# A change to a kernel

A Trainium2 kernel in raw Bass. Each change is traced through the code before it is run; then its result is given, and at the end why.

## The inputs

From the reference program:

~~~python
kernel_name = 'mk_adj_ffn_d2_adj_r2_04e87b'
~~~

The reference program's inputs, by name, type and shape:

~~~text
x: float32 [8, 1024, 128]
adj: int32 [8, 1024, 1024]
L0_gnn_W: float32 [128, 128]
L0_gnn_a: float32 [256, 1]
L0_ffn_gamma: float32 [128]
L0_ffn_beta: float32 [128]
L0_ffn_Wr: float32 [128, 8]
L0_ffn_br: float32 [8]
L0_ffn_W1: float32 [8, 128, 256]
L0_ffn_b1: float32 [8, 256]
L0_ffn_W2: float32 [8, 256, 128]
L0_ffn_b2: float32 [8, 128]
L1_gnn_W: float32 [128, 128]
L1_gnn_a: float32 [32]
L1_ffn_Wr: float32 [128, 8]
L1_ffn_br: float32 [8]
L1_ffn_ln_g: float32 [8, 128]
L1_ffn_ln_b: float32 [8, 128]
L1_ffn_W1: float32 [8, 128, 512]
L1_ffn_b1: float32 [8, 512]
L1_ffn_W2: float32 [8, 512, 128]
L1_ffn_b2: float32 [8, 128]
~~~

## The kernel

This version passes the check below. Parts that the changes do not touch are left out, as marked.

~~~python
import concourse.bass as bass
from concourse import mybir
from contextlib import ExitStack
P = 128
B, N, D = 8, 1024, 128
NT = N // P
HALF = N // 2
EPS = 1e-5
FP32, FP32R, BF16 = mybir.dt.float32, mybir.dt.float32r, mybir.dt.bfloat16
FP8, I32, U32 = mybir.dt.float8e4, mybir.dt.int32, mybir.dt.uint32
ALU = mybir.AluOpType
ACT = mybir.ActivationFunctionType
AX = mybir.AxisListType
def wait(eng, s, v):
    if not isinstance(v, int) or v > 0:
        eng.wait_ge(s, v)
# ... lines 17 to 20 left out
RW = 144
TB = 256
TT = TB // P
NB = B * N * 2 // TB + 7
ES = B * N + TB
DUMMY = 8 * ES
ROWS = DUMMY + TB
# ... lines 28 to 31 left out
MOST = B * N // TB
# ... lines 33 to 36 left out
assert all((2 * N * c - E * (TB - 1) + TB - 1) // TB >= b + n for c, b, n in zip(PLACED[:2], BEGIN, BLOCKS))
# ... lines 38 to 40 left out
def router(nc, sb, sem, K, L, px, Wr, br, W1, b1, W2, b2, gamma, beta, RB, ex, padt, G, over, tb):
    last = L == 1
# ... lines 43 to 45 left out
    x_sb, ident, tab = K["x"], K["ident"], K["tab"]
    rows_d, pk_d = K["xs_dram"], K["pk_dram"][L]
    S = lambda n: sem(f"r{L}_{n}")
    T = lambda n, s, d: sb(f"r{L}_{n}", s, d)
# ... lines 50 to 52 left out
    betw = None if last else T("betw", [P, P], FP32)
    row = T("row", [P, RB, 2, NT, RW], FP32)
    stats = T("stats", [P, NT, 6], FP32)
    mv = T("mv", [P, NT, 2], FP32)
# ... lines 57 to 62 left out
    XTf = T("XTf", [P, N], FP32)
# ... lines 64 to 94 left out
    s_st, s_mv, s_v, s_vr, s_pwi, s_rs, s_nb = S("st"), S("mv"), S("v"), S("vr"), S("pwi"), S("rs"), S("nb")
# ... lines 96 to 101 left out
    def sp_setup(sp):
        sp.dma_start(wr[:, :], Wr).then_inc(s_w, 16)
        sp.dma_start(brb[:, :], br.rearrange("(o e) -> o e", o=1).to_broadcast([P, E])).then_inc(s_w, 16)
        with nc.allow_non_contiguous_dma(reason="small"):
            if not last:
# ... lines 107 to 110 left out
            for v, col in ((gamma, HB), (beta, HB + 1)):
                if last:
# ... lines 113 to 156 left out
    def pool_scatter(pool, c, k, t0=0, t1=NT):
# ... lines 158 to 161 left out
        for t in range(t0, t1):
            pool.indirect_dma_start(rows_d, bass.IndirectOffsetOnAxis(ap=pos[:, c % 2, k, t:t + 1], axis=0),
                                    row[:, c % RB, k, t, :], None, bounds_check=ROWS - 1, oob_is_err=False).then_inc(s_sc[c % RB], 16)
    def dve_setup(dve):
        dve.memset(ohb[:, :, :], 0.0).then_inc(s_k, 1)
        dve.memset(row[:, :, :, :, D:RW], 0.0).then_inc(s_k, 1)
# ... lines 168 to 170 left out
        dve.tensor_scalar(firsts[:, :], blki[:, :], float(TB), float(TB), ALU.mult, ALU.add).then_inc(s_k, 1)
# ... lines 172 to 175 left out
        if last:
# ... lines 177 to 183 left out
    def dve_biases(dve):
        if not last:
            dve.wait_ge(s_brp, 1)
            dve.tensor_tensor(brb[:, :], brb[:, :], px[1][:, 0:E], ALU.add).then_inc(s_br, 1)
            dve.wait_ge(s_br, 1)
    def dve_statistics(dve, c):
        xt = lambda t: x_sb[:, c * NT + t, :]
        for t in range(NT):
            ins = dve.bn_stats(stats[:, t, :], xt(t))
        ins.then_inc(s_st, 1)
        hold(dve, (s_st, c + 1), (s_nb, c))
        for t in range(NT):
            ins = dve.bn_aggr(mv[:, t, :], stats[:, t, :])
# ... lines 197 to 199 left out
        dve.tensor_scalar(pwi[:, 0, :], mv[:, :, 1], 1.0 + EPS, EPS * EPS, ALU.mult, ALU.add).then_inc(s_v, 1)
        dve.tensor_scalar(vr[:, 0, :], mv[:, :, 1], EPS, None, ALU.add).then_inc(s_v, 1)
# ... lines 202 to 205 left out
    def dve_shift(dve, c):
        dve.wait_ge(s_rs, c + 1)
        wait(dve, s_xl, 2 * (c - 1))
        dve.scalar_tensor_tensor(nb[:, c % 2, :], mv[:, :, 0], -1.0, pwo[:, c % 2, 0, :], ALU.mult, ALU.mult).then_inc(s_nb, 1)
    def dve_choose(dve, c):
# ... lines 211 to 215 left out
        if last:
            dve.tensor_tensor(lg[:, :, :], lgr[:, :, :], wide(pwo[:, c % 2, 1, :]), ALU.mult).then_inc(s_lgu, 1)
            dve.wait_ge(s_lgu, c + 1)
            dve.tensor_tensor(lg[:, :, :], lg[:, :, :], biases, ALU.add).then_inc(s_r, 1)
        else:
            dve.tensor_tensor(lg[:, :, :], lgr[:, :, :], biases, ALU.add).then_inc(s_lgu, 1)
# ... lines 222 to 224 left out
        for k in range(2):
# ... lines 226 to 230 left out
            dve.scalar_tensor_tensor(cand[:, k, :, :], cand[:, k, :, :], -float(E), io, ALU.mult, ALU.add).then_inc(s_r, 1)
# ... lines 232 to 236 left out
            if k == 0:
                dve.scalar_tensor_tensor(lg2[:, :, :], oh[:, 0, :, :], -3.0e38, lg[:, :, :], ALU.mult, ALU.add).then_inc(s_oh, 1)
# ... lines 239 to 242 left out
        dve.tensor_tensor(ohb[:, 0:NT, :], oh[:, 0, :, :], oh[:, 1, :, :], ALU.add).then_inc(s_oh, 1)
    def dve_place(dve, c):
# ... lines 245 to 248 left out
        dve.tensor_copy(row[:, q, :, :, D].bitcast(I32), ids[:, :, :]).then_inc(s_meta, 1)
        dve.wait_ge(s_e, c + 1)
        dve.tensor_scalar(wgt[:, 2, :], wgt[:, 1, :], 1.0, None, ALU.add).then_inc(s_t, 1)
        dve.wait_ge(s_t, 5 * c + 1)
        dve.reciprocal(row[:, q, 0, :, D + 1], wgt[:, 2, :]).then_inc(s_meta, 1)
        dve.wait_ge(s_meta, 3 * c + 2)
        dve.tensor_tensor(row[:, q, 1, :, D + 1], wgt[:, 1, :], row[:, q, 0, :, D + 1], ALU.mult).then_inc(s_meta, 1)
        dve.tensor_scalar(ids[:, :, :], ids[:, :, :], float(2 * N), None, ALU.add).then_inc(s_t, 1)
        dve.wait_ge(s_pf, c + 1)
        dve.tensor_tensor(pall[:, :, :], pfs[:, 0:NT, :], run[:, :].unsqueeze(1).to_broadcast([P, NT, E]), ALU.add).then_inc(s_t, 1)
        dve.wait_ge(s_t, 5 * c + 3)
        dve.tensor_tensor(run[:, :], run[:, :], pfs[:, NT, :], ALU.add).then_inc(s_t, 1)
# ... lines 261 to 264 left out
        dve.tensor_reduce(posf[:, :, :], pk[:, :, :, :], AX.X, ALU.add).then_inc(s_r, 1)
        dve.wait_ge(s_r, c * NR + 12)
        dve.tensor_copy(pos[:, v, :, :], posf[:, :, :]).then_inc(s_pos, 1)
    def dve_table(dve, n):
# ... lines 269 to 276 left out
        dve.scalar_tensor_tensor(cnt[:, :], run[:, :], float(TB - 1 if most else 0), run0[:, :], ALU.add, ALU.subtract).then_inc(s_q, 1)
# ... lines 278 to 286 left out
        dve.scalar_tensor_tensor(jump[:, :], jump[:, :], float(ES // TB), nbk[:, 0:E - 1], ALU.add, ALU.subtract).then_inc(s_q, 1)
# ... lines 288 to 301 left out
        dve.scalar_tensor_tensor(start, b, taken[:, 0:1], start, ALU.add, ALU.add).then_inc(s_u, 1)
# ... lines 303 to 308 left out
        if not most:
            dve.tensor_tensor(cbi[:, :], cbi[:, :], nbk[:, :], ALU.subtract).then_inc(s_u, 1)
            dve.wait_ge(s_u, 5 * n + 2)
            dve.tensor_scalar(cbi[:, :], cbi[:, :], -1.0, float(k), ALU.mult, ALU.add).then_inc(s_u, 1)
# ... lines 313 to 315 left out
            dve.tensor_tensor(taken[:, :], taken[:, :], cbi[:, :], ALU.add).then_inc(s_u, 1)
            dve.wait_ge(s_u, 5 * n + 5)
    def pe_setup(pe):
        if not last:
# ... lines 320 to 323 left out
    def pe_transpose(pe, c, g):
# ... lines 325 to 327 left out
        else:
            wait(pe, s_pf, c)
            if c == 0 and not last:
                pe.wait_ge(s_br, 1)
        for t in range(4):
            ins = pe.transpose(px[g][:, t * P:(t + 1) * P], row[:, c % RB, 0, g * 4 + t, 0:D], ident[:, :])
# ... lines 334 to 345 left out
    def act_normalise(act, c):
# ... lines 347 to 349 left out
        for t in range(NT):
            ins = act.activation(row[:, q, 0, t, 0:D], x_sb[:, c * NT + t, :], ACT.Identity, scale=pwo[:, v, 0, t:t + 1], bias=nb[:, v, t:t + 1])
            if t % 4 == 3:
                ins.then_inc(s_xl, 1)
    def act_copy(act, c):
        q = c % RB
        act.wait_ge(s_xl, c * 2 + 2)
        act.activation(row[:, q, 1, :, 0:D], row[:, q, 0, :, 0:D], ACT.Copy).then_inc(s_dup, 1)
# ... lines 358 to 369 left out
    R.sp_setup, R.sp_params, R.sp_packed, R.sp_placed, R.sp_pads, R.sp_padded = sp_setup, sp_params, sp_packed, sp_placed, sp_pads, sp_padded
    R.pool_setup, R.pool_roots, R.pool_gate, R.pool_scatter = pool_setup, pool_roots, pool_gate, pool_scatter
    R.dve_setup, R.dve_biases, R.dve_statistics, R.dve_shift, R.dve_choose, R.dve_place, R.dve_table = dve_setup, dve_biases, dve_statistics, dve_shift, dve_choose, dve_place, dve_table
    R.pe_setup, R.pe_transpose, R.pe_logits, R.pe_prefix = pe_setup, pe_transpose, pe_logits, pe_prefix
    R.act_normalise, R.act_copy, R.act_evacuate, R.act_logits, R.act_prefix = act_normalise, act_copy, act_evacuate, act_logits, act_prefix
    R.row = row
    R.s_k, R.s_br, R.s_lgr, R.s_exd, R.s_pf = s_k, s_br, s_lgr, s_exd, s_pf
    return R
def expert_blocks(nc, sem, K, L, layer, R, mem, banks, WB):
    H = layer[2].shape[2]
    HB = H // P
    EX = HB + 2 + D
    NM = NB * HB
    AHEAD, SKEW = 3, 3
    last = L == 1
    x_sb, ident, tab = K["x"], K["ident"], K["tab"]
    rows_d, y_d, pk_d = K["xs_dram"], K["y_dram"], K["pk_dram"][L]
    S = lambda n: sem(f"f{L}_{n}")
    Xb, wp, w1h, w1l, XTf, XTh, XTl, g, yt, ys = (mem[n] for n in "Xb wp w1h w1l XTf XTh XTl g yt ys".split())
    w1 = [w[:, 0:H] for w in wp]
    w2 = [w[:, H:H + HB * D].rearrange("p (k d) -> p k d", d=D) for w in wp]
    ex = [w[:, H + HB * D:H + HB * D + EX] for w in wp]
    yb = mem.get("yb")
    hps = [b[:, 0:TB] for b in banks[0:3]]
    ops = [b[:, 0:TT * D].rearrange("p (r d) -> p r d", d=D) for b in banks[3:5]]
    xps = banks[5][:, 0:TB]
    s_X = [S(f"X{i}") for i in range(XB)]
    s_W = [S(f"W{i}") for i in range(WB)]
    s_xp, s_XT, s_XTl, s_wh, s_wl = S("xp"), S("XT"), S("XTl"), S("wh"), S("wl")
# ... lines 399 to 404 stand in the diff
    def sp_load(sp, i):
        e = sp.value_load(tab[0:1, 0, i:i + 1], min_val=0, max_val=E - 1)
        first = sp.value_load(tab[0:1, 1, i:i + 1], min_val=0, max_val=DUMMY)
        if i >= XB:
            sp.wait_ge(s_ys[(i - XB) % YB], 16 * TT * ((i - XB) // YB + 1))
        sp.dma_start(Xb[:, i % XB, :, :], rows_d[bass.ds(first, TB), :].rearrange("(p r) w -> p r w", r=TT)).then_inc(s_X[i % XB], 16)
        if i >= WB:
            sp.wait_ge(s_yt, i - WB + 1)
        sp.dma_start(wp[i % WB], pk_d[bass.ds(e, 1), :, :].rearrange("o p w -> (o p) w")).then_inc(s_W[i % WB], 16)
# ... lines 414 to 419 stand in the diff
    def act_finish(act):
        for b in range(B):
            act.wait_ge(s_add, 2 * b + 2)
            act.dma_start(K["out"][:, b, :, :], x_sb[:, b * NT:(b + 1) * NT, :]).then_inc(s_o, 16)
        act.wait_ge(s_o, 16 * B)
    def pool_blocks(pool, between):
        for i in range(NB):
            pool.wait_ge(s_ysc, i + 1)
            for r in range(TT):
                pool.indirect_dma_start(y_d.rearrange("n k d -> (n k) d"), bass.IndirectOffsetOnAxis(ap=Xb[:, i % XB, r, D:D + 1].bitcast(U32), axis=0),
                                        ys[:, i % YB, r, :], None, bounds_check=2 * B * N - 1, oob_is_err=False).then_inc(s_ys[i % YB], 16)
            between(i)
    def dve_blocks(dve, between):
        def split_x(i):
            dve.wait_ge(s_XT, 2 * i + 2)
            wait(dve, s_h, (i - 3) * HB)
            dve.tensor_tensor(XTl[:, i % 4, :], XTf[:, i % 2, :], XTh[:, i % 4, :], ALU.subtract).then_inc(s_XTl, 1)
        def split_w(i):
            dve.wait_ge(s_wh, i + 1)
            dve.tensor_tensor(w1l[:, i % 4, :], w1[i % WB], w1h[:, i % 4, :], ALU.subtract).then_inc(s_wl, 1)
        def gate_block(i):
            dve.wait_ge(s_y, (i + 1) * HB)
            b2b = ex[i % WB][:, HB + 2:EX].unsqueeze(1).to_broadcast([P, TT, D])
            wait(dve, s_ysc, i - 1)
            dve.tensor_tensor(yt[:, i % 2, :, :], ops[i % 2][:, :, :], b2b, ALU.add).then_inc(s_yt, 1)
            dve.wait_ge(s_yt, i + 1)
            wait(dve, s_ys[i % YB], 16 * TT * (i // YB))
            dve.tensor_tensor(ys[:, i % YB, :, :], yt[:, i % 2, :, :], Xb[:, i % XB, :, D + 1:D + 2].to_broadcast([P, TT, D]), ALU.mult).then_inc(s_ysc, 1)
        for i in range(AHEAD):
            split_w(i)
            split_x(i)
        for i in range(NB):
            if i + AHEAD < NB:
                split_x(i + AHEAD)
                split_w(i + AHEAD)
            if i:
                gate_block(i - 1)
# ... lines 457 to 462 stand in the diff
            dve.tensor_tensor(xb, xb, yb[:, b % 4, :, 0, :], ALU.add).then_inc(s_add, 1)
            dve.wait_ge(s_add, 2 * b + 1)
            dve.tensor_tensor(xb, xb, yb[:, b % 4, :, 1, :], ALU.add).then_inc(s_add, 1)
    def pe_blocks(pe, before, between):
        def transpose_block(i):
            pe.wait_ge(s_X[i % XB], 16 * (i // XB + 1))
            wait(pe, s_XT, 2 * i)
            for r in range(TT):
                ins = pe.transpose(xps[:, r * P:(r + 1) * P], Xb[:, i % XB, r, 0:D], ident[:, :])
            ins.then_inc(s_xp, 1)
        def hidden(m):
            i, k = m // HB, m % HB
            t, sl = i % 4, slice(k * P, (k + 1) * P)
            if k == 0:
                pe.wait_ge(s_wl, i + 1)
                pe.wait_ge(s_XTl, i + 1)
            wait(pe, s_g, m - 2)
            pe.matmul(hps[m % 3], w1h[:, t, sl], XTh[:, t, :], start=True, stop=False)
            pe.matmul(hps[m % 3], w1h[:, t, sl], XTl[:, t, :], start=False, stop=False)
            pe.matmul(hps[m % 3], w1l[:, t, sl], XTh[:, t, :], start=False, stop=True).then_inc(s_h, 1)
        def outputs(m):
            i, k = m // HB, m % HB
            pe.wait_ge(s_g, m + 1)
            if k == 0:
                wait(pe, s_yt, i - 1)
# ... lines 488 to 529 left out
    F.sp_load, F.sp_finish, F.pool_blocks, F.dve_blocks, F.dve_finish = sp_load, sp_finish, pool_blocks, dve_blocks, dve_finish
    F.pe_blocks, F.act_blocks, F.act_finish = pe_blocks, act_blocks, act_finish
    return F
def place(area, start, shape, dtype=FP32):
    n = 1
    for v in shape:
        n *= v
    words = n * {FP32: 4, FP32R: 4, I32: 4, BF16: 2, FP8: 1}[dtype] // 4
    flat = area[:, start:start + words]
    if dtype != FP32:
        flat = flat.bitcast(dtype)
    names = "abcdef"[:len(shape)]
    return flat.rearrange(f"p ({' '.join(names)}) -> p {' '.join(names)}", **dict(zip(names, shape))), start + words
# ... lines 543 to 546 left out
def block_memory(early, late, rounded, H, WB):
    HB = H // P
    mem = {}
    mem["over"], n = place(early, 0, [E, MOST])
    mem["G"], n = place(early, n, [MOST, E - 1])
    mem["tb"], n = place(early, n, [3, MOST])
    mem["Xb"], n = place(early, n, [XB, TT, RW])
    mem["wp"] = []
    for i in range(WB):
        w, n = place(early, n, [H + HB * D + HB + 2 + D])
        mem["wp"].append(w)
    mem.update(rounded)
    mem["XTf"], n = place(late, 0, [2, TB])
    mem["g"], n = place(late, n, [6, TB])
    mem["yt"], n = place(late, n, [2, TT, D])
    mem["padt"], n = place(late, n, [TT, RW])
    return mem, n
def phase_gat0(nc, sb, pb, sem, K, x_dram, adj, W, a, layer, matrices):
    x_sb, mask_dram = K["x"], K["mask_dram"]
    early, spare = sb("early", [P, 12288], FP32), sb("spare", [P, 2 * NT * N // 4], FP32)
    with nc.sbuf_tensor("late", [P, 2 * NT * HALF], FP32) as late:
        pass
    rounded, rest = reuse(sb, 2 * NT * HALF, layer[2].shape[2])
    raw, n = place(early, 0, [NT, N], I32)
    clip, n = place(early, n, [NT, N], BF16)
    mask0, _ = place(spare, 0, [2, NT, N], FP8)
    mask1 = sb("mask1", [P, 2, NT, HALF], FP8)
    xl = sb("xl", [P, NT, D], FP32)
    xT = sb("xT", [P, N], FP32)
    V = sb("V", [P, 2, NT, D + 1], FP32)
    Pt, _ = place(late, 0, [2, NT, HALF])
    u = sb("u", [P, 2, N], FP32)
    stats = sb("stats", [P, NT, 6], FP32)
    mv = sb("mv", [P, NT, 2], FP32)
# ... lines 581 to 599 left out
    ident, identb = K["ident"], K["identb"]
# ... lines 601 to 607 left out
    WB = 8
    mem, _ = block_memory(early, rest, rounded, layer[2].shape[2], WB)
    mem["ys"], _ = place(spare, 0, [YB, TT, D])
    R = router(nc, sb, sem, K, 0, sbc, *layer, RB=2,
# ... lines 612 to 614 left out
    F = expert_blocks(nc, sem, K, 0, layer, R, mem, banks, WB)
# ... lines 616 to 621 left out
    s_stat, s_m, s_var, s_rstd, s_xl = sem("g0_stat"), sem("g0_m"), sem("g0_var"), sem("g0_rstd"), sem("g0_xl")
# ... lines 623 to 638 left out
    with nc.Block() as block:
        @block.sync
        def _(sp):
# ... lines 642 to 645 left out
            sp.dma_start(x_sb[:, 0:NT, :], x_v[:, 0, :, :]).then_inc(s_x0, 16)
# ... lines 647 to 650 left out
            sp.dma_start(x_sb[:, NT:B * NT, :].rearrange("p (b t) d -> p b t d", t=NT), x_v[:, 1:B, :, :]).then_inc(s_xr, 16)
            R.sp_setup(sp)
            def pack(L):
                W1, W2 = matrices[L]
                H, pk_d = W1.shape[2], K["pk_dram"][L]
# ... lines 656 to 675 left out
            for i in range(NB):
# ... lines 677 to 682 left out
                F.sp_load(sp, i)
            for hf in range(2):
                sp.wait_ge(s_mst[hf], B * 16)
            F.sp_finish(sp)
        @block.gpsimd
        def _(pool):
# ... lines 689 to 692 left out
            def deviation(c):
                pool.wait_ge(s_var, c + 1)
                pool.tensor_tensor(rstd[:, :, :], mv[:, :, 1:2], powc[:, :, :], ALU.pow).then_inc(s_rstd, 1)
# ... lines 696 to 736 left out
            F.pool_blocks(pool, between)
        @block.vector
        def _(dve):
# ... lines 740 to 752 left out
            def moments(c):
                xt = lambda t: x_sb[:, bass.ds(c * NT + t, 1), :].rearrange("p o d -> p (o d)")
                for t in range(NT):
                    ins = dve.bn_stats(stats[:, t, :], xt(t))
                ins.then_inc(s_stat, 1)
                hold(dve, (s_stat, c + 1))
                for t in range(NT):
                    ins = dve.bn_aggr(mv[:, t, :], stats[:, t, :])
                ins.then_inc(s_m, 1)
                dve.wait_ge(s_m, c + 1)
                dve.tensor_scalar(mv[:, :, 1:2], mv[:, :, 1:2], EPS, None, ALU.add).then_inc(s_var, 1)
            def normalise(c):
                xt = lambda t: x_sb[:, bass.ds(c * NT + t, 1), :].rearrange("p o d -> p (o d)")
                dve.wait_ge(s_rstd, c + 1)
                wait(dve, s_xp, c * 2)
                for t in range(NT):
                    ins = dve.tensor_scalar(xl[:, t, :], xt(t), mv[:, t, 0:1], rstd[:, t, :], ALU.subtract, ALU.mult)
# ... lines 770 to 788 left out
            def finish(b, s, g):
# ... lines 790 to 794 left out
                dve.scalar_tensor_tensor(den[:, t0:t0 + n], lone[:, t0:t0 + n], float(N), d, ALU.mult, ALU.add).then_inc(s_den, 1)
# ... lines 796 to 799 left out
            def update(b, s):
                dve.wait_ge(s_rd, b * 6 + 6)
                dve.wait_ge(s_hsum, b + 1)
                for t in range(NT):
                    dve.wait_ge(s_att, b * NT + t + 1)
                    ins = dve.scalar_tensor_tensor(att[:, s, t, :], hsum[:, s, :], lr[:, s, t:t + 1], att[:, s, t, :], ALU.mult, ALU.add)
# ... lines 806 to 808 left out
                xb = x_sb[:, bass.ds(b * NT, NT), :].rearrange("p t d -> p (t d)")
                dve.scalar_tensor_tensor(xb, att[:, s, :, :].rearrange("p t d -> p (t d)"), 0.0, xb, ALU.max, ALU.add).then_inc(s_up, 1)
            def update_negative(b):
                xb = x_sb[:, bass.ds(b * NT, NT), :].rearrange("p t d -> p (t d)")
                dve.wait_ge(s_e, b + 1)
                dve.wait_ge(s_up, b * 2 + 1)
                dve.scalar_tensor_tensor(xb, neg[:, :, :].rearrange("p t d -> p (t d)"), -1.0, xb, ALU.add, ALU.add).then_inc(s_up, 1)
# ... lines 816 to 869 left out
                    clip_adj(1, 0)
                if b == LAST - 1:
                    R.dve_table(dve, 0)
            steps(step)
            def between(i):
                if i == 0:
                    update(B - 1, LAST % 2)
                if i == 2:
                    update_negative(B - 1)
                if i == 3:
                    dve.wait_ge(s_up, 2 * B)
                    R.dve_statistics(dve, B - 1)
                if i == 4:
                    R.dve_choose(dve, B - 2)
                if i == 6:
                    R.dve_shift(dve, B - 1)
                if i == 7:
                    R.dve_place(dve, B - 2)
                if i == 8:
                    R.dve_table(dve, 1)
                if i == 12:
                    R.dve_choose(dve, B - 1)
                if i == 16:
                    R.dve_place(dve, B - 1)
                if i == 17:
                    R.dve_table(dve, 2)
            hold(dve, (s_out, B * NT))
            F.dve_blocks(dve, between)
        @block.tensor
        def _(pe):
            pe.wait_ge(s_w, 48)
            pe.transpose(misc[:, 0:P], Wext[:, 0:D], ident[:, :]).then_inc(s_wt, 1)
            pe.wait_ge(s_dv, 1)
            pe.matmul(out[0][:, 0:2], WT[:, :], a2[:, :], start=True, stop=True).then_inc(s_wt, 1)
            pe.wait_ge(s_dv, 3)
            pe.wait_ge(s_setup, 3)
            def attend(b, s, t):
                pe.wait_ge(s_Pt[t // 4], b + 1)
                g = t // 3
                wait(pe, s_att, (b - 1) * NT + sum(HG[g]))
                c0 = (t - HG[g][0]) * (D + 1)
                for j in range(NT):
                    ins = pe.matmul(out[g][:, c0:c0 + D + 1], Pt[:, t // 4, j, (t % 4) * P:(t % 4 + 1) * P], V[:, s, j, :],
                                    start=(j == 0), stop=(j == NT - 1))
                ins.then_inc(s_out, 1)
            def transpose_adj(c, t):
                pe.wait_ge(s_clip, c * NT + t + 1)
                wait(pe, s_mask, c * NT + t - 1)
                for j in range(NT):
                    ins = pe.transpose(adjT[t % 2][:, j, :], clip[:, t, :].rearrange("p (q j) -> p j q", j=NT)[:, j, :], identb[:, :])
                ins.then_inc(s_adjT[t % 2], 1)
            def project(c, f, part):
                if part < 2:
                    g = part
                    if g == 0:
                        wait(pe, s_hsum, c)
# ... lines 926 to 1004 left out
            F.pe_blocks(pe, before, between)
        @block.scalar
        def _(act):
# ... lines 1008 to 1115 left out
            F.act_blocks(act, between)
def phase_gat1(nc, sb, pb, sem, K, W, a, layer):
    NH, HD, ALPHA = 8, D // 8, 0.2
    C = HD + 1
    ONE = 0x38383838
    STEEP = 1e20
    BY_DVE = (2, 2, 2, 1) * (NH // 4)
    E2, E1R = slice(0, NH), slice(32, 32 + NH)
    x_sb, ident = K["x"], K["ident"]
    mask_dram = K["mask_dram"]
    S = lambda n: sem(f"g1_{n}")
    T = lambda n, s, d: sb(f"g1_{n}", s, d)
    early = T("early", [P, 11712], FP32)
    with nc.sbuf_tensor("g1_late", [P, 14528], FP32) as late:
        pass
    rounded, rest = reuse(sb, 14528, layer[2].shape[2])
    mask, G = [None, None], [None, None]
    mask[0], n = place(early, 0, [NT, N], FP8)
    G[0], n = place(early, n, [NT, NH, 3, 2 * C], BF16)
    g32, n = place(early, n, [NT, NH, 2 * C])
    xT, n = place(early, n, [2, N])
    xl, n = place(early, n, [NT, D])
    hV, n = place(early, n, [NT, D + 2 * NH])
    near, n = place(late, 0, [3, NT, N], FP8)
    mask[1], n = place(late, n, [NT, N], FP8)
    G[1], n = place(late, n, [NT, NH, 3, 2 * C], BF16)
# ... lines 1142 to 1149 stand in the diff
    Wext = T("Wext", [P, D + 2 * NH], FP32)
    ab = T("ab", [P, 2 * HD], FP32)
    We = T("We", [P, 32 + NH], FP32)
    ones8 = T("ones8", [NH, P], FP32)
    largest2 = T("largest2", [NH, 1], FP32)
    diag2 = T("diag2", [NH, NH], FP32)
    nd = T("nd", [P, 2, NT, NH], FP32)
    steep = T("steep", [P, 2, NT, NH], FP32)
    dmax = T("dmax", [P, NH], FP32)
    zz = T("zz", [P, 4, NT, NH], FP32)
    wtmp = zz[:, :, :, :].rearrange("p k t h -> p (k t h)").rearrange("p (k d) -> p k d", d=D)
    FF = T("FF", [P, 2, NT, NH], FP32)
    EE = T("EE", [P, 2, 2, NT, NH], FP32)
    parts = T("parts", [P, 2 * 3 * NT * NH * C], FP32)
    Af, Bf, n = [None, None], [None, None], 0
    for s in range(2):
        Af[s], n = place(parts, n, [NT, NH, C])
        Bf[s], n = place(parts, n, [NT, NH, 2 * C])
    t1 = T("t1", [P, NT, NH, C], FP32)
    t2 = T("t2", [P, NT, NH, C], FP32)
    rden = T("rden", [P, NT, NH, 1], FP32)
    misc = pb("g1_misc", [P, 512], FP32)
    e1_ps = pb("g1_e1_ps", [P, 2, 512], FP32)
    ap = pb("g1_ap", [P, 512], FP32)
    bp = [pb(f"g1_bp{i}", [P, 2, 512], FP32) for i in range(2)]
# ... lines 1175 to 1178 left out
    WB, SOON = 8, 5
    mem, n = block_memory(early, rest, rounded, layer[2].shape[2], SOON)
    for i in range(3):
        w, n = place(rest, n, [mem["wp"][0].shape[1]])
        mem["wp"].append(w)
    mem["ys"], _ = place(parts, 0, [YB, TT, D])
    mem["yb"], _ = place(late, 0, [4, NT, 2, D])
    R = router(nc, sb, sem, K, 1, [e1_ps[:, 0, :], e1_ps[:, 1, :]], *layer, RB=2,
               ex=place(early, NT * N // 4, [E, EX])[0], padt=mem["padt"], G=mem["G"], over=mem["over"], tb=mem["tb"])
    yb, _ = place(R.row[:, :, :, :, :].rearrange("p q k t w -> p (q k t w)"), 0, [2, NT, 2, D])
    banks = [bp[0][:, 0, :], bp[0][:, 1, :], ap[:, :], bp[1][:, 0, :], bp[1][:, 1, :], misc[:, :]]
    F = expert_blocks(nc, sem, K, 1, layer, R, mem, banks, WB)
    s_c, s_w, s_ws, s_mask = S("c"), S("w"), S("ws"), S("mask")
    s_add, s_st, s_m, s_var, s_rstd, s_xl, s_xp, s_xT, s_hp, s_hV = (S(n) for n in "add st m var rstd xl xp xT hp hV".split())
    s_yl = [S(f"yl{i}") for i in range(2)]
    s_lo, s_dg, s_mx, s_dM, s_nd, s_zf, s_zd, s_z, s_F, s_E, s_we = (S(n) for n in "lo dg mx dM nd zf zd z F E we".split())
    s_gv, s_g32, s_hi, s_rem, s_mid, s_G = (S(n) for n in "gv g32 hi rem mid G".split())
    s_row_ready = [S(f"row{i}") for i in range(3)]
# ... lines 1197 to 1199 left out
    NORM, TRANSPOSE, EVAC_XT, PROJECT, EVAC_H, STEEPNESS, EXPONENTS, FACTORS, SCALED, HIGH, MIDDLE, REMAINDER, LOW = \
# ... lines 1201 to 1210 left out
        eng.tensor_tensor(t1[:, :, :, :], Bf[s][:, :, :, 0:C], eb(0), ALU.mult).then_inc(s_prod, 1)
        eng.tensor_tensor(t2[:, :, :, :], Af[s][:, :, :, :], Bf[s][:, :, :, C:2 * C], ALU.subtract).then_inc(s_prod, 1)
    def combine_second(eng, b, s):
        eb = lambda k: EE[:, s, k, :, :].unsqueeze(3).to_broadcast([P, NT, NH, C])
        eng.wait_ge(s_prod, b * 3 + 2)
        eng.tensor_tensor(t2[:, :, :, :], t2[:, :, :, :], eb(1), ALU.mult).then_inc(s_prod, 1)
        eng.wait_ge(s_prod, b * 3 + 3)
        eng.tensor_tensor(t1[:, :, :, :], t1[:, :, :, :], t2[:, :, :, :], ALU.add).then_inc(s_sum, 1)
    def add(eng, b):
        eng.wait_ge(s_rden, b + 1)
        onx = t2[:, :, :, 0:HD]
        eng.tensor_tensor(onx, t1[:, :, :, 0:HD], rden[:, :, :, :].to_broadcast([P, NT, NH, HD]), ALU.mult).then_inc(s_on, 1)
        eng.wait_ge(s_on, b + 1)
        xb = x_sb[:, b * NT:(b + 1) * NT, :].rearrange("p t (h d) -> p t h d", d=HD)
        eng.tensor_tensor(xb, xb, onx, ALU.add).then_inc(s_x, 1)
    def steps(step):
        for b in range(-1, B + 1):
            ordinary = b < B - 1
            step(b, b - 2 if ordinary else -1, b - 3 if b < B else -1, 1 <= b <= B, 0 <= b < B, b <= B - 2)
    LAST, END = B - 1, B
    def ends(b):
        return b == B
    def more(b):
        return b < B - 2
    with nc.Block() as block:
# ... lines 1236 to 1244 stand in the diff
            R.sp_setup(sp)
            def load_row(b, h):
                k = b * NH + h
                if h == 0:
                    sp.wait_ge(s_e1st, (b + 1) * 16)
                wait(sp, s_cmp, k - 2)
                wait(sp, s_cmpA, k - 2)
                sp.dma_start(s_row[:, k % 3, :], rows_dram[bass.ds(b, 1), h, :].to_broadcast([P, N])).then_inc(s_row_ready[k % 3], 16)
            def step(b, r, q, done, work, prepare):
                s = b % 2
                if work:
                    for h in range(4):
                        if b == 0 and h == 1:
                            load_outputs(5)
                            load_outputs(6)
                        load_row(b, h)
                if prepare:
                    if work:
                        sp.wait_ge(s_near, b * NH + 1)
                    wait(sp, s_ap, b * NT)
                    sp.dma_start(mask[1 - s].bitcast(I32),
                                 mask_dram[bass.ds(b + 1, 1), :, :, :].rearrange("o p j i -> (o p) j i")).then_inc(s_mask, 16)
                if b == -1:
                    load_outputs(2)
                    load_outputs(3)
                    R.sp_params(sp)
                    load_outputs(4)
                if work:
                    for h in range(4, NH):
                        if b == 0 and h == 5:
                            load_outputs(7)
                        load_row(b, h)
                if prepare:
                    sp.wait_ge(s_e1, b + 2)
                    sp.dma_start(rows_dram[bass.ds(b + 1, 1), :, :].rearrange("o h n -> (o h) n"), e1T[E1R, :]).then_inc(s_e1st, 16)
            steps(step)
            R.sp_packed(sp)
            sp.wait_ge(s_ap, LAST * NH)
            sp.wait_ge(s_G, B)
            sp.wait_ge(s_xp, 2 * B)
            for i in range(NB):
                if i in BEGIN:
                    R.sp_placed(sp, BEGIN.index(i))
                if i == 40:
                    R.sp_pads(sp)
                if i == BEGIN[2]:
                    R.sp_padded(sp)
                if i == SOON:
                    hold(sp, (s_ap, B * NH), (s_bp, B * NH))
                F.sp_load(sp, i)
            F.sp_finish(sp)
        @block.gpsimd
        def _(pool):
            pool.memset(ones8[:, :], 1.0).then_inc(s_c, 1)
# ... lines 1299 to 1305 stand in the diff
                if b == -1:
                    deviation(0)
                    R.pool_setup(pool)
                    for c in range(1, B):
                        deviation(c)
                if 0 <= r < B:
                    R.pool_roots(pool, r)
                if b == LAST:
                    R.pool_roots(pool, B - 3)
                if q >= 0:
                    R.pool_gate(pool, q)
                if done and not ends(b):
                    combine(pool, b - 1, 1 - s)
                if done and not ends(b):
                    add(pool, b - 1)
                if q >= 0:
                    R.pool_scatter(pool, q, 0)
                    if b == LAST:
                        R.pool_roots(pool, B - 2)
                        R.pool_gate(pool, B - 3)
                    R.pool_scatter(pool, q, 1)
                if b == LAST:
                    R.pool_scatter(pool, B - 3, 0)
                if b == END:
                    R.pool_scatter(pool, B - 3, 1)
            steps(step)
            def between(i):
                if i == 1:
                    R.pool_gate(pool, B - 2)
                if i == 3:
                    R.pool_roots(pool, B - 1)
                if i == 4:
                    R.pool_scatter(pool, B - 2, 0)
                    R.pool_scatter(pool, B - 2, 1)
                if i == 10:
                    R.pool_gate(pool, B - 1)
                if i == 13:
                    R.pool_scatter(pool, B - 1, 0)
                    R.pool_scatter(pool, B - 1, 1)
            F.pool_blocks(pool, between)
        @block.vector
        def _(dve):
            dve.wait_ge(s_w, 32)
            for k in range(2):
                dve.tensor_tensor(wtmp[:, k, :].rearrange("p (h d) -> p h d", d=HD), Wext[:, 0:D].rearrange("p (h d) -> p h d", d=HD),
                                  ab[:, k * HD:(k + 1) * HD].unsqueeze(1).to_broadcast([P, NH, HD]), ALU.mult).then_inc(s_ws, 1)
            dve.wait_ge(s_ws, 2)
            for k in range(2):
                dve.reduce_sum(Wext[:, D + k * NH:D + (k + 1) * NH], wtmp[:, k, :].rearrange("p (h d) -> p h d", d=HD), AX.X).then_inc(s_ws, 1)
            dve.memset(We[:, :], 0.0).then_inc(s_we, 1)
            dve.wait_ge(s_ws, 4)
            dve.wait_ge(s_we, 1)
            dve.tensor_copy(We[:, E2], Wext[:, D + NH:CE]).then_inc(s_we, 1)
# ... lines 1359 to 1377 stand in the diff
                if n == NORM:
                    dve.wait_ge(s_rstd, c + 1)
                    wait(dve, s_xp, c * 2)
                    for t in range(NT):
                        ins = dve.tensor_scalar(xl[:, t, :], xt(t), mv[:, c * NT + t, 0:1], rstd[:, c * NT + t:c * NT + t + 1], ALU.subtract, ALU.mult)
                        if t % 4 == 3:
                            ins.then_inc(s_xl, 1)
            def prepare_at(c, f, n):
                e1, e2 = hV[:, :, D:D + NH], hV[:, :, D + NH:CE]
                if n in EVAC_H:
                    g = EVAC_H.index(n)
                    t0, k = HG[g]
                    dve.wait_ge(s_hp, c * 3 + g + 1)
                    dve.tensor_copy(hV[:, t0:t0 + k, :], misc[:, 0:k * CE].rearrange("p (t c) -> p t c", c=CE)).then_inc(s_hV, 1)
                if n == LARGEST:
                    dve.wait_ge(s_e1p, c * 2 + 2)
                    dve.reduce_max(largest2[:, :], e1_ps[E2, :, :].rearrange("p g n -> p (g n)"), AX.X).then_inc(s_lo, 1)
                    dve.wait_ge(s_lo, c + 1)
                    wait(dve, s_mx, c)
                    dve.tensor_scalar(diag2[:, :], ident[E2, E2], largest2[:, :], None, ALU.mult).then_inc(s_dg, 1)
                if n == STEEPNESS:
                    dve.wait_ge(s_mx, c + 1)
                    dve.tensor_copy(dmax[:, :], MX).then_inc(s_dM, 1)
                    dve.wait_ge(s_hV, c * 3 + 3)
                    dve.tensor_scalar(nd[:, f, :, :], e2, -1.0, None, ALU.mult).then_inc(s_nd, 1)
                    dve.tensor_scalar(steep[:, f, :, :], e2, STEEP, None, ALU.mult).then_inc(s_nd, 1)
                if n == EXPONENTS:
# ... lines 1405 to 1409 left out
                    dve.tensor_tensor(zz[:, 1, :, :], e1, mx, ALU.add).then_inc(s_zd, 1)
# ... lines 1411 to 1432 left out
                    dve.wait_ge(s_mid, c + 1)
                    dve.wait_ge(s_rem, c + 1)
                    dve.tensor_tensor(G[f][:, :, :, 2, :], g32[:, :, :, :], G[f][:, :, :, 1, :], ALU.subtract).then_inc(s_G, 1)
            def compare(b, s, h):
                k = b * NH + h
                dve.wait_ge(s_row_ready[k % 3], (k // 3 + 1) * 16)
                hold(dve, (s_bp, k - 2))
                for j in range(BY_DVE[h]):
                    ins = dve.tensor_scalar(near[:, k % 3, j, :], s_row[:, k % 3, :], nd[:, s, j, h:h + 1], None, ALU.is_ge, saturate=False)
                ins.then_inc(s_cmp, 1)
            def keep_neighbours(b, s, h):
                k = b * NH + h
                dve.wait_ge(s_cmp, k + 1)
                dve.wait_ge(s_cmpA, k + 1)
                if h == 0:
                    dve.wait_ge(s_mask, (b + 1) * 16)
                nu = near[:, k % 3, :, :].bitcast(U32)
                dve.tensor_tensor(nu, nu, mask[s].bitcast(U32), ALU.bitwise_and).then_inc(s_near, 1)
            def sum_parts(b, s, h):
                k = b * NH + h
                dve.wait_ge(s_bp, k + 1)
                dve.reduce_sum(Bf[s][:, :, h, :].rearrange("p (g t) c -> p g t c", g=2),
                               bp[h % 2][:, :, 0:4 * 6 * C].rearrange("p g (t s c) -> p g t c s", s=3, c=2 * C), AX.X).then_inc(s_Bf, 2)
                dve.wait_ge(s_ap, k + 1)
                dve.tensor_copy(Af[s][:, h, :, :], ap[:, 0:NH * C].rearrange("p (h c) -> p h c", c=C)).then_inc(s_Af, 1)
# ... lines 1458 to 1468 stand in the diff
                for h in range(NH if b < END else 0):
                    if work:
                        compare(b, s, h)
                    if b == -1 and h < 3:
                        add_outputs(h + 2)
                    if prepare:
                        prepare_at(b + 1, 1 - s, 2 * h)
                    if work:
                        keep_neighbours(b, s, h)
                        if h:
                            sum_parts(b, s, h - 1)
                    if b == 0 and h in (1, 3, 5):
                        add_outputs(5 + h // 2)
                    if h == 0 and done:
                        sum_parts(b - 1, 1 - s, NH - 1)
                    if h == 0 and 0 <= r < B:
                        dve.wait_ge(s_x, r + 1)
                        R.dve_statistics(dve, r)
                    if h == 1 and 0 <= r < B:
                        R.dve_shift(dve, r)
                    if h == 3 and q >= 0:
                        R.dve_place(dve, q)
                    if h == 4 and b == LAST:
                        R.dve_table(dve, 0)
                    if h == 3 and done:
# ... lines 1494 to 1513 left out
                    if more(b):
                        normalise_at(b + 2, 2 * h)
                        normalise_at(b + 2, 2 * h + 1)
            steps(step)
            def between(i):
# ... lines 1519 to 1524 left out
                if i == 3:
                    dve.wait_ge(s_sum, B)
                    dve.reciprocal(rden[:, :, :, :], t1[:, :, :, HD:C]).then_inc(s_rden, 1)
                    add(dve, B - 1)
# ... lines 1529 to 1544 left out
            F.dve_blocks(dve, between)
            F.dve_finish(dve)
        @block.tensor
        def _(pe):
# ... lines 1549 to 1655 left out
            F.pe_blocks(pe, before, between)
        @block.scalar
        def _(act):
# ... lines 1659 to 1673 left out
            def prepare_at(c, f, n):
# ... lines 1675 to 1678 left out
                if n == FACTORS:
# ... lines 1680 to 1682 left out
                    act.activation(FF[:, 0, :, :], zz[:, 0, :, :], ACT.Exp, bias=K["lift"][:, :]).then_inc(s_F, 1)
                    act.activation(FF[:, 1, :, :], zz[:, 0, :, :], ACT.Exp, bias=K["lift"][:, :], scale=ALPHA).then_inc(s_F, 1)
# ... lines 1685 to 1748 left out
                if i == 4:
                    R.act_prefix(act, B - 2)
                if i == 8:
                    R.act_normalise(act, B - 1)
                if i == 10:
                    R.act_evacuate(act, B - 1, 0)
                    R.act_evacuate(act, B - 1, 1)
                if i == 11:
                    R.act_copy(act, B - 1)
                if i == 12:
                    R.act_logits(act, B - 1)
                if i == 16:
                    R.act_prefix(act, B - 1)
            hold(act, (s_ap, B * NH), (s_bp, B * NH))
            F.act_blocks(act, between)
            F.act_finish(act)
def build(nc, A, out, stop=9):
    outer = ExitStack()
    with outer:
        sem = lambda n: outer.enter_context(nc.semaphore(n))
        keep = lambda n, s, d: outer.enter_context(nc.sbuf_tensor(n, s, d))
        K = dict(x=keep("x_sb", [P, B * NT, D], FP32), mask_dram=nc.dram_tensor("mask_dram", (B, P, NT, N // 4), I32, kind="Internal").ap(),
                 ident=keep("ident", [P, P], FP32), identb=keep("identb", [P, P], BF16), lift=keep("lift", [P, 1], FP32))
        K["rows_dram"] = nc.dram_tensor("rows_dram", (B, 8, N), FP32, kind="Internal").ap()
        K["xs_dram"] = nc.dram_tensor("xs_dram", (ROWS, RW), FP32, kind="Internal").ap()
# ... lines 1774 to 1779 stand in the diff
        with nc.Block() as block:
            @block.gpsimd
            def _(pool):
                pool.memset(K["ident"][:, :], 0.0).then_inc(s_c, 1)
                pool.memset(K["identb"][:, :], 0.0).then_inc(s_c, 1)
                pool.memset(K["lift"][:, :], 40.0).then_inc(s_c, 1)
                pool.wait_ge(s_c, 3)
                for m in (K["ident"], K["identb"]):
                    pool.affine_select(out=m[:, :], in_=m[:, :], compare_op=ALU.not_equal, fill=1.0,
                                       base=0, pattern=[[-1, P]], channel_multiplier=1).then_inc(s_c, 1)
                pool.wait_ge(s_c, 5)
        def phase(f, *args):
            with ExitStack() as ctx:
                sb = lambda n, s, d: ctx.enter_context(nc.sbuf_tensor(n, s, d))
                pb = lambda n, s, d: ctx.enter_context(nc.psum_tensor(n, s, d))
                own = []
                def own_sem(n):
                    own.append(nc.alloc_semaphore(name=n))
                    return own[-1]
                f(nc, sb, pb, own_sem, K, *args)
                nc.clear_and_free_semaphores(own)
                nc.all_engine_barrier()
        layers = [[A[f"L{L}_ffn_" + n] for n in ("Wr", "br", "W1", "b1", "W2", "b2") + (("gamma", "beta"), ("ln_g", "ln_b"))[L]] for L in range(2)]
        phase(phase_gat0, A["x"], A["adj"], A["L0_gnn_W"], A["L0_gnn_a"], layers[0], [(m[2], m[4]) for m in layers])
        phase(phase_gat1, A["L1_gnn_W"], A["L1_gnn_a"], layers[1])
# ... lines 1805 to 1819 left out
~~~

## The check

Each version is built for the chip and then run in the instruction-level simulator with its race detector on. The run must end, and the outputs must be finite and agree with the reference within bounds. A version can fail by a data race, a semaphore race, a deadlock, NaN or inf, wrong values, a read of memory that it has not written, or a refusal by the build. The simulator fills memory that was never written with NaN and refuses most reads of bytes that still belong to an earlier tile.

## Change 1, to the kernel above

~~~diff
--- before.py
+++ after.py
@@ -399,6 +399,7 @@
     s_h, s_g, s_y, s_yt, s_ysc = S("h"), S("g"), S("y"), S("yt"), S("ysc")
     s_ys = [S(f"ys{i}") for i in range(YB)]
     s_yl = [S(f"yl{i}") for i in range(4)]
+    y_first, _ = place(R.row[:, :, :, :, :].rearrange("p q k t w -> p (q k t w)"), 0, [NT, 2, D])
     s_add, s_o = S("add"), S("out")
     class F:
         pass
@@ -414,6 +415,8 @@
     def sp_finish(sp):
         for i in range(YB):
             sp.wait_ge(s_ys[i], 16 * TT * len(range(i, NB, YB)))
+        if not last:
+            sp.dma_start(y_first, y_d[0:N, :, :].rearrange("(p t) k d -> p t k d", t=NT)).then_inc(s_yl[0], 16)
         for b in range(B if last else 0):
             wait(sp, s_add, 2 * (b - 3))
             sp.dma_start(yb[:, b % 4, :, :, :], y_d[b * N:(b + 1) * N, :, :].rearrange("(p t) k d -> p t k d", t=NT)).then_inc(s_yl[b % 4], 16)
@@ -457,6 +460,22 @@
             between(i)
         gate_block(NB - 1)
     def dve_finish(dve):
+        if not last:
+            x0, stats, mv = x_sb[:, 0:NT, :], K["y_stats"], K["y_mv"]
+            dve.wait_ge(s_yl[0], 16)
+            dve.tensor_tensor(x0, x0, y_first[:, :, 0, :], ALU.add).then_inc(s_add, 1)
+            dve.wait_ge(s_add, 1)
+            dve.tensor_tensor(x0, x0, y_first[:, :, 1, :], ALU.add).then_inc(s_add, 1)
+            dve.wait_ge(s_add, 2)
+            for t in range(NT):
+                ins = dve.bn_stats(stats[:, t, :], x_sb[:, t, :])
+            ins.then_inc(s_add, 1)
+            dve.wait_ge(s_add, 3)
+            for t in range(NT):
+                ins = dve.bn_aggr(mv[:, t, :], stats[:, t, :])
+            ins.then_inc(s_add, 1)
+            dve.wait_ge(s_add, 4)
+            dve.tensor_scalar(mv[:, 0:NT, 1], mv[:, 0:NT, 1], EPS, None, ALU.add).then_inc(s_add, 1)
         for b in range(B if last else 0):
             dve.wait_ge(s_yl[b % 4], 16 * (b // 4 + 1))
             xb = x_sb[:, b * NT:(b + 1) * NT, :]
@@ -1142,8 +1161,7 @@
     s_row, n = place(late, n, [3, N])
     e1T = T("e1T", [32 + NH, N], FP32)
     rows_dram = K["rows_dram"]
-    stats = T("stats", [P, NT, 6], FP32)
-    mv = T("mv", [P, B * NT, 2], FP32)
+    stats, mv = K["y_stats"], K["y_mv"]
     rstd = T("rstd", [P, B * NT], FP32)
     powc = T("powc", [P, NT], FP32)
     y_d = K["y_dram"]
@@ -1236,9 +1254,8 @@
         @block.sync
         def _(sp):
             def load_outputs(b):
-                wait(sp, s_add, 2 * (b - 1))
+                wait(sp, s_add, 2 * (b - 2))
                 sp.dma_start(yb[:, b % 2, :, :, :], y_d[b * N:(b + 1) * N, :, :].rearrange("(p t) k d -> p t k d", t=NT)).then_inc(s_yl[b % 2], 16)
-            load_outputs(0)
             sp.dma_start(Wext[:, 0:D], W).then_inc(s_w, 16)
             sp.dma_start(ab[:, :], a.rearrange("(o e) -> o e", o=1).to_broadcast([P, 2 * HD])).then_inc(s_w, 16)
             load_outputs(1)
@@ -1299,7 +1316,7 @@
             pool.memset(powc[:, :], -0.5).then_inc(s_c, 1)
             pool.wait_ge(s_c, 2)
             def deviation(c):
-                pool.wait_ge(s_var, c + 1)
+                wait(pool, s_var, c)
                 pool.tensor_tensor(rstd[:, c * NT:(c + 1) * NT], mv[:, c * NT:(c + 1) * NT, 1], powc[:, :], ALU.pow).then_inc(s_rstd, 1)
             def step(b, r, q, done, work, prepare):
                 s = b % 2
@@ -1359,19 +1376,19 @@
             dve.tensor_copy(We[:, E1R], Wext[:, D:D + NH]).then_inc(s_we, 1)
             def add_outputs(c):
                 xb = x_sb[:, c * NT:(c + 1) * NT, :]
-                dve.wait_ge(s_yl[c % 2], 16 * (c // 2 + 1))
+                dve.wait_ge(s_yl[c % 2], 16 * ((c + 1) // 2))
                 dve.tensor_tensor(xb, xb, yb[:, c % 2, :, 0, :], ALU.add).then_inc(s_add, 1)
-                dve.wait_ge(s_add, 2 * c + 1)
+                dve.wait_ge(s_add, 2 * c - 1)
                 dve.tensor_tensor(xb, xb, yb[:, c % 2, :, 1, :], ALU.add).then_inc(s_add, 1)
-                dve.wait_ge(s_add, 2 * c + 2)
+                dve.wait_ge(s_add, 2 * c)
                 for t in range(NT):
                     ins = dve.bn_stats(stats[:, t, :], x_sb[:, c * NT + t, :])
                 ins.then_inc(s_st, 1)
-                dve.wait_ge(s_st, c + 1)
+                dve.wait_ge(s_st, c)
                 for t in range(NT):
                     ins = dve.bn_aggr(mv[:, c * NT + t, :], stats[:, t, :])
                 ins.then_inc(s_m, 1)
-                dve.wait_ge(s_m, c + 1)
+                dve.wait_ge(s_m, c)
                 dve.tensor_scalar(mv[:, c * NT:(c + 1) * NT, 1], mv[:, c * NT:(c + 1) * NT, 1], EPS, None, ALU.add).then_inc(s_var, 1)
             def normalise_at(c, n):
                 xt = lambda t: x_sb[:, bass.ds(c * NT + t, 1), :].rearrange("p o d -> p (o d)")
@@ -1458,11 +1475,10 @@
             def step(b, r, q, done, work, prepare):
                 s = b % 2
                 if b == -1:
-                    add_outputs(0)
+                    normalise_at(0, NORM)
                     add_outputs(1)
-                    normalise_at(0, NORM)
                 if b == 1:
-                    dve.wait_ge(s_add, 2 * B)
+                    dve.wait_ge(s_add, 2 * B - 2)
                     R.dve_setup(dve)
                 if b == END:
                     sum_parts(b - 1, 1 - s, NH - 1)
@@ -1774,6 +1790,8 @@
         K["y_dram"] = nc.dram_tensor("y_dram", (B * N, 2, D), FP32, kind="Internal").ap()
         K["pk_dram"] = [nc.dram_tensor(f"pk{L}_dram", (E, P, 2 * H + H // P + 2 + D), FP32, kind="Internal").ap() for L, H in ((0, 256), (1, 512))]
         K["tab"] = keep("tab", [P, 2, NB], I32)
+        K["y_stats"] = keep("y_stats", [P, NT, 6], FP32)
+        K["y_mv"] = keep("y_mv", [P, B * NT, 2], FP32)
         K["out"] = out.rearrange("b (p t) d -> p b t d", t=NT)
         K["rmax"] = bass.bass_isa.ReduceOp.max
         s_c = sem("consts")
~~~

### Trace

1. The hunks, in order.
 - `expert_blocks`: new view `y_first` over `R.row`, shape [NT, 2, D].
 - `sp_finish`: for layer 0, one DMA from `y_d[0:N]` into `y_first`, raising `s_yl[0]` by 16.
 - `dve_finish`: for layer 0, adds both halves of `y_first` to `x_sb[:, 0:NT]`, then runs `bn_stats`, `bn_aggr` and +EPS into `K["y_stats"]` and `K["y_mv"]`, counting on `s_add`.
 - `phase_gat1`: `stats` and `mv` become the kept tensors.
 - SP of `phase_gat1`: `load_outputs(0)` goes, and the wait becomes 2*(b-2).
 - Pool: `deviation(c)` waits for `s_var` >= c.
 - DVE: `add_outputs` counts shift by one chunk.
 - DVE `step`: `add_outputs(0)` goes, `normalise_at(0, NORM)` comes first, and the setup wait becomes 2*B-2.
 - `build`: kept tensors `y_stats` [P, 8, 6] and `y_mv` [P, 64, 2].

2. Size of `y_first`. It takes 8*2*128 = 2048 words. `row` is [P, RB, 2, NT, RW] = 2*2*8*144 = 4608 words with RB=2, so the view fits. In layer 1 the view is made but not used, because both users test `not last`.

3. Is `row` free when SP writes `y_first`? `sp_finish` first waits, for each i, for `s_ys[i]` to reach `16 * TT * len(range(i, NB, YB))`. Every y scatter has therefore landed, and `y_d[0:N]` is complete. The scatter of block i follows `s_ysc`, whose gating reads the `Xb` loaded from `rows_d`, which the row scatters filled. PE transposes and `act_copy` reads of `row` precede those scatters. The waits tying each load to its row scatters are in left-out lines (677 to 682). Nothing printed contradicts this order, so no fault is claimed here.

4. Space. `y_stats` and `y_mv` add 192 + 512 bytes per partition for the whole run. `phase_gat1` gives the same 704 bytes back, so only `phase_gat0` grows. Its total cannot be formed from the printed lines.

5. Layer 1 counts in `add_outputs`, with chunk 0 gone. c=1 uses slot 1, `s_yl[1]` >= 16*((1+1)//2) = 16, the first load on that slot. c=2 uses slot 0, 16*(3//2) = 16, again the first load since `load_outputs(0)` is gone. c=3 needs 32 on slot 1, the second. c=6 needs 16*3 = 48 on slot 0, after loads 2, 4 and 6. c=7 needs 64 on slot 1, after 1, 3, 5 and 7. `s_add` waits are 1 and 2 for c=1, and 13 and 14 for c=7. The setup wait of 2*B-2 = 14 agrees.

6. Slot reuse in `load_outputs`. `wait(sp, s_add, 2 * (b - 2))`: b=3 reuses slot 1 and waits for 2, the end of chunk 1. b=4 waits for 4, the end of chunk 2 on slot 0. b=2 waits for nothing, which is right, since slot 0 has no earlier load. b=7 waits for 10, the end of chunk 5. These close.

7. `deviation`. c=0: `wait(pool, s_var, 0)` emits nothing, by the helper's `v > 0` test. c=1 waits for 1, which `add_outputs(1)` gives. So `deviation(0)` reads `mv[:, 0:NT, 1]` on the strength of the phase boundary alone, and those bytes must be written in phase 0 by the new branch of `dve_finish`. `normalise_at(0, NORM)` then waits for `s_rstd` >= 1, which pool gives without needing DVE, so moving it to the front makes no cycle.

8. Who calls the new branch in phase 0? The vector block of `phase_gat0` ends with `hold(dve, (s_out, B * NT))`, `F.dve_blocks(dve, between)`, and the next line is `@block.tensor`. No left-out marker stands there. Line counting confirms it: after the marker that ends at 869, `clip_adj(1, 0)` is 870, `F.dve_blocks` is 897, `@block.tensor` is 898, and the last printed line before the marker "926" is 925. There is no room for a call. The only `F.dve_finish(dve)` is in `phase_gat1`.

9. Does the diff add the call? The hunk at 457 adds 16 lines, and 1 + 2 + 16 = 19 equals the offset of the next hunk, 1142 to 1161. Nothing was inserted between. `between` is printed whole and does not call it, and `dve_blocks` ends in `gate_block(NB - 1)`. The new body for layer 0 is therefore never emitted.

10. What remains in phase 0. SP calls `F.sp_finish(sp)`, so the DMA into `y_first` is issued as SP's last instruction, with `.then_inc(s_yl[0], 16)`. Its only waiter was `dve.wait_ge(s_yl[0], 16)` in the uncalled body. SP does not wait either. The block ends, and `phase` runs `nc.clear_and_free_semaphores(own)`, with `f0_yl0` in `own`. The Trainium skill's DMA page says that only the full 16 means the data has landed, and puts about 2 µs of fixed cost on a DMA. Nothing orders those 16 increments with the clear. That is a clear racing increments in flight, and a freed semaphore may take them late.

11. Consequences further on. The late write into `row`'s bytes is also unordered with phase 1's tensors, which take over that SBUF. Pool's `deviation(0)` reads `y_mv[:, 0:NT, 1]`, which nothing wrote, so NaN would reach `rstd`. Chunk 0 of `x_sb` also never gets its layer 0 output.

12. Ranking. The missing call is certain on every schedule. The clear of `f0_yl0` comes at the end of phase 0, before any phase 1 instruction, so an unordered clear is the first thing to be met. The unwritten `y_mv` read follows at the start of phase 1, and would be the report if the clear were not flagged. The data race on the old `row` bytes is third. The forecast is a semaphore race, with the unwritten read as the near alternative.

Verdict before the run: it fails with a semaphore race (chance of passing: 3 in 100).

### Result

The version read memory that it had not written, or went out of bounds.

~~~text
RuntimeError: Attempt to read data for sbuf tensor y_mv (id: 12) accessed memory that's uninitialized
~~~

## Trying a fix

Steps 8 and 9 found it, and step 11 names this read: `y_mv` is unwritten because `phase_gat0` never calls `F.dve_finish(dve)`. The repair calls it after `F.dve_blocks`. Its fifth `s_add` increment lacks a waiter, so a closing wait for 5 is added.

~~~diff
--- before.py
+++ after.py
@@ -477,4 +477,5 @@
             dve.wait_ge(s_add, 4)
             dve.tensor_scalar(mv[:, 0:NT, 1], mv[:, 0:NT, 1], EPS, None, ALU.add).then_inc(s_add, 1)
+            dve.wait_ge(s_add, 5)
         for b in range(B if last else 0):
             dve.wait_ge(s_yl[b % 4], 16 * (b // 4 + 1))
@@ -915,4 +916,5 @@
             hold(dve, (s_out, B * NT))
             F.dve_blocks(dve, between)
+            F.dve_finish(dve)
         @block.tensor
         def _(pe):
~~~

The call emits the adds, statistics and +EPS for chunk 0, so `deviation(0)` reads written values and `s_yl[0]` has a waiter. The waits for 1 to 5 match five increments, and SP's wait for the scatters needs nothing from the new body, so no cycle arises. The build already held the kept tensors. The remaining risk is a race on `row` or `x_sb` whose ordering rests on left-out lines. Chance of passing: 88 in 100.

The patched version passed the check.

The run confirms that the missing call was the fault; the patched version was not run on a chip. The patch cures it by emitting the adds and statistics that the change intended, and gives up no part of the change. The added `dve.wait_ge(s_add, 5)` holds DVE until the last `s_add` increment of phase 0; the need for it is not proven.

## Why change 1 failed

The rule is the check's own: a version can fail by a read of memory that it has not written, and a function that is defined but not called emits no instruction. Before the change, `add_outputs(0)` filled chunk 0 of `mv` inside `phase_gat1`, and `pool.wait_ge(s_var, c + 1)` held `deviation(0)` until that was done.

A chip would be harmed too (not run): chunk 0 would be normalised with whatever the kept tensor held, and `x_sb[:, 0:NT]` would never receive the layer 0 expert output.

The trace in hindsight. The cause was reached in steps 8, 9 and 11. Step 12 went wrong in ranking the clear first. It took it that `nc.clear_and_free_semaphores(own)` meets increments still in flight and that the checker reports this before phase 1. Neither what the end of `nc.Block()` waits for nor how a clear is checked is printed, so that was a possibility. Step 10 already went too far in stating it as a fact: "Nothing orders those 16 increments with the clear" and "That is a clear racing increments in flight". Step 11 did the same in calling the late write into `row`'s bytes unordered with phase 1's tensors. The unwritten read needs no timing at all: it is there on every schedule. Step 12 ranked by which fault is met first; ranking the certain before the possible would have put the read first.

Step 11's "NaN would reach `rstd`" is also off: the simulator refused the read itself.

The runs do not show whether the clear or the late write into `row` was a fault. In the patched version `dve.wait_ge(s_yl[0], 16)` is emitted, so DVE stays in the phase until that DMA has landed.

To carry over. When a change moves a tensor's first writes into a helper of an earlier phase, check that this phase calls the helper; a read that no emitted instruction precedes with a write is there on every schedule.
